# A change to a kernel

A Trainium2 kernel in raw Bass. Each change is traced through the code before it is run; then its result is given, and at the end why.

## The inputs

The reference program's inputs, by name, type and shape:

~~~text
x: float32 [6250, 64]
src: int32 [200000]
dst: int32 [200000]
edge_attr_16: float32 [200000, 16]
edge_attr_32: float32 [200000, 32]
L0_gnn_msg_w1: float32 [3, 144, 64]
L0_gnn_msg_b1: float32 [3, 64]
L0_gnn_msg_w2: float32 [3, 64, 64]
L0_gnn_msg_b2: float32 [3, 64]
L0_gnn_upd_w: float32 [3, 128, 64]
L0_gnn_upd_b: float32 [3, 64]
L1_gnn_W_f: float32 [160, 64]
L1_gnn_b_f: float32 [64]
L1_gnn_W_s: float32 [160, 64]
L1_gnn_b_s: float32 [64]
L1_gnn_gamma: float32 [64]
L1_gnn_beta: float32 [64]
L3_gnn_u: float32 [256, 64]
L3_gnn_W1: float32 [96, 128]
L3_gnn_b1: float32 [128]
L3_gnn_W2: float32 [192, 64]
L3_gnn_b2: float32 [64]
~~~

## The kernel

This version passes the check below. Parts that the changes do not touch are left out, as marked.

~~~python
from contextlib import ExitStack, contextmanager
import concourse.bass as bass
from concourse import mybir
F32 = mybir.dt.float32
I32 = mybir.dt.int32
BF16 = mybir.dt.bfloat16
FP16 = mybir.dt.float16
ALU = mybir.AluOpType
ACT = mybir.ActivationFunctionType
AX = mybir.AxisListType.X
P = 128
N = 6250
E = 200000
D = 64
E16, E32 = 16, 32
# ... lines 16 to 18 left out
NW = -(-N // P)
NPAD = NW * P
LASTW = N - (NW - 1) * P
GT = 4
GE = GT * P
RUNS = (E + (GT - 1) * NW * NW) // GT
NG = -(-(RUNS + NW * (P - 1)) // P)
NG += -NG % 8
NS = NG * GE
NRUN = NG * P
CF = E // P
TAIL = E - P * CF
OC = 8
NOCT = -(-(CF + 1) // OC)
C = NOCT * OC
LAST = CF - (NOCT - 1) * OC
assert 0 <= LAST < OC and TAIL > 0 and NOCT % 2 == 0
WB = 52
PADKEY = 60 * P
assert NW <= WB < PADKEY // P
RW = 56
SRC_F, DST_F, SRC_I, DST_I, HERE, THERE = range(6)
A16, A32 = 6, 6 + E16
# ... lines 42 to 45 left out
FILL = 114
assert (NS // P) % FILL == 0
def build(nc, x, src, dst, ea16, ea32, w1, b1, w2, b2, wu, bu, wf, bf, ws, bs, gamma, beta, v1, c1, v2, c2, out):
    ctx = ExitStack()
    def sb(name, shape, dt=F32):
        return ctx.enter_context(nc.sbuf_tensor(name, shape, dt))
    stage_sems = [[]]
    def sem(name):
        stage_sems[-1].append(nc.alloc_semaphore(name))
        return stage_sems[-1][-1]
    @contextmanager
    def new_stage():
        stage_sems.append([])
        yield
        nc.clear_and_free_semaphores(stage_sems.pop())
        nc.all_engine_barrier()
    def dram(name, shape, dt=F32):
        return nc.dram_tensor(name, shape, dt, kind="Internal").ap()
    with ctx:
        by_src = dram("by_src", [NS, RW])
# ... lines 66 to 71 stand in the diff
        iota_f = sb("iota_f", [P, P])
        iota_b = sb("iota_b", [P, P], BF16)
        ident = sb("ident", [P, P])
        ident_b = sb("ident_b", [P, P], BF16)
# ... lines 76 to 80 left out
        window_of = sb("window_of", [1, 2, 4 * P], I32)
        window_base = sb("window_base", [P, 2, 4 * P])
# ... lines 83 to 104 left out
        banks = [ctx.enter_context(nc.psum_tensor(f"bank{i}", [P, 512], F32)) for i in range(7)]
        bank_bf = ctx.enter_context(nc.psum_tensor("bank_bf", [P, 1024], BF16))
# ... lines 107 to 109 left out
        def then(dve, ins):
            vector_count[0] += 1
            ins.then_inc(vector_step, 1)
            dve.wait_ge(vector_step, vector_count[0])
        def rolling(eng, steps, width, last_lag, tick):
            lead = -(-(width + last_lag) // width)
            whole = steps // width
            def at(i, k):
                def part(lag):
                    s = i * width + (k - lag)
                    if isinstance(i, int) and not 0 <= s < steps:
                        return None
                    return (k - lag) % width, s, i * width + (k - lag + 1), i + ((k - lag) // width + 1)
# ... lines 123 to 130 left out
        def at_least(eng, s, value, scale=1):
            if isinstance(value, int) and value <= 0:
                return
            eng.wait_ge(s, value * scale)
        def by_slot(eng, steps, width, f):
            for h in range(width):
                f(h, 0)
            with eng.Fori(1, steps // width) as i:
                for h in range(width):
                    f(h, i)
            for h in range(steps % width):
                f(h, steps // width)
        order = ExitStack()
        def ob(name, shape, dt=F32):
            return order.enter_context(nc.sbuf_tensor(name, shape, dt))
# ... lines 146 to 150 left out
        hots = [ob(f"hots{k}", [P, 2 * OC, WB], BF16) for k in range(2)]
# ... lines 152 to 164 left out
        before = ob("before", [P, 4, NW])
# ... lines 166 to 171 left out
        fill = ob("fill", [P, FILL, RW])
# ... lines 173 to 187 left out
        filled, filled_dst = sem("filled"), sem("filled_dst")
# ... lines 189 to 196 left out
        with ExitStack() as stack:
# ... lines 198 to 228 left out
            def _(sp):
# ... lines 230 to 234 left out
                def spread(v):
# ... lines 236 to 271 left out
                for o in range(2):
# ... lines 273 to 278 left out
                    sp.dma_start(window_of[:, o, :], window_row[o]).then_inc(windows_out[o], 16)
                    sp.dma_start(window_base[:, o, :], base_row[o].broadcast_to([P, 4 * P])).then_inc(windows_out[o], 16)
                    sp.wait_ge(windows_out[o], 64)
            @block.scalar
# ... lines 283 to 292 stand in the diff
                then(dve, dve.memset(keys_i[0][:, CF:C], PADKEY))
                dve.memset(keys_i[1][:, CF:C], PADKEY).then_inc(keys_in, 1)
                dve.memset(place[:], 0.0)
                then(dve, dve.memset(tables[0][:], 0.0))
# ... lines 297 to 418 left out
        def sort_edges():
            rec = [ob(f"sort_rec{h}", [P, OC, RW]) for h in range(2)]
            st16 = [ob(f"st16_{h}", [P, OC, E16]) for h in range(2)]
            st32 = [ob(f"st32_{h}", [P, OC, E32]) for h in range(2)]
            slots = [ob(f"slots{h}", [P, OC], I32) for h in range(2)]
# ... lines 424 to 427 left out
            here = ob("here", [P, 4, 2])
# ... lines 429 to 444 left out
            def compared(t):
                bank, at, width = blocks[t]
                return same[bank][:, at:at + width]
            with nc.Block() as block:
                @block.sync
                def _(sp):
                    def load(h, i):
                        at_least(sp, copied[h], 4 * i)
                        cols = bass.ds((2 * i + h) * OC, OC)
                        sp.dma_start(st16[h][:], e16_c[:, cols, :]).then_inc(staged[h], 16)
                        sp.dma_start(st32[h][:], e32_c[:, cols, :]).then_inc(staged[h], 16)
# ... lines 456 to 459 left out
                    sp.dma_start(st32[h][0:TAIL, LAST, :], ea32[P * CF:, :]).then_inc(tail_in, 16)
                    sp.wait_ge(tail_in, 32)
                    cols = slice((steps - 1) * OC, (steps - 1) * OC + LAST)
                    sp.dma_start(st16[h][:, 0:LAST, :], e16_c[:, cols, :]).then_inc(staged[h], 16)
# ... lines 464 to 469 stand in the diff
                        act.activation(r[:, :, THERE], ones[:, 0:OC], ACT.Copy, scale=0.0).then_inc(s["constant"], 1)
                    act.wait_ge(s["constant"], 2)
                    def tick(part):
                        if p := part(0):
# ... lines 474 to 476 left out
                            act.activation(hots_t[h][:], bank_bf[0:2 * WB, :], ACT.Copy).then_inc(s["turned_sb"], 1)
                        if p := part(0):
# ... lines 479 to 481 left out
                            cols = bass.ds(st * OC, OC)
                            act.activation(rec[h][:, :, A16:A16 + E16], st16[h][:], ACT.Copy).then_inc(copied[h], 1)
                            act.activation(rec[h][:, :, A32:A32 + E32], st32[h][:], ACT.Copy).then_inc(copied[h], 1)
                            act.activation(rec[h][:, :, SRC_F:DST_F + 1], both_f[:, cols, :], ACT.Copy).then_inc(copied[h], 1)
# ... lines 486 to 573 left out
                    def tick(part):
                        if p := part(0):
                            h, st, n, nth = p
                            at_least(dve, s["hots_turned"], n - 2)
                            at_least(dve, s["picked"], 2 * (n - 2))
                            window_hots(dve, hots[h], st * OC).then_inc(s["hots_ready"], 1)
                        if p := part(1):
                            h, st, n, nth = p
                            for u in range(2):
                                grow(n, u)
                                rank_low(h, n, u)
                                pick(h, n, u)
                                settle(h, n, nth, u)
                    rolling(dve, steps, 2, 1, tick)
                @block.tensor
                def _(pe):
                    def tick(part):
# ... lines 591 to 598 left out
                        if p := part(0):
                            h, st, n, nth = p
                            pe.wait_ge(s["turned_sb"], n)
                            for u in range(2):
# ... lines 603 to 610 left out
                                cols = hots_t[h][:, 4 * u * P:4 * (u + 1) * P]
                                for t in range(4):
                                    to, width = compared(t), (t + 1) * P
                                    pe.matmul(to, lhsT=cols[:, t * P:width], rhs=cols[:, 0:width], start=True, stop=False,
                                              skip_group_check=True)
# ... lines 616 to 620 left out
                                for c in range(4):
                                    for q in range(2):
                                        last = pe.matmul(looked[u][:, c * 2 * NW:(c + 1) * 2 * NW],
                                                         lhsT=cols[0:WB, c * P:(c + 1) * P],
                                                         rhs=tables[u][:, q, :, :].rearrange("p o w -> p (o w)"),
# ... lines 626 to 631 stand in the diff
            steps = NG // MG
            rec = [ob(f"move_rec{h}", [P, MG, GT * RW]) for h in range(W)]
            ids_i = ob("run_ids_i", [P, MG], I32)
            spare = ob("spare", [P, MG])
# ... lines 636 to 642 stand in the diff
            runs_out = by_dst.rearrange("(r j) f -> r (j f)", j=GT)
            with nc.Block() as block:
                @block.sync
                def _(sp):
                    def load(h, i):
                        at_least(sp, moved[h], 16 * MG * i)
# ... lines 649 to 654 stand in the diff
                    def write(h, i):
# ... lines 656 to 661 stand in the diff
                                out=runs_out, out_offset=bass.IndirectOffsetOnAxis(ap=target[h][:, g:g + 1], axis=0),
                                in_=rec[h][:, g, :], in_offset=None).then_inc(moved[h], 16)
                    pool.wait_ge(filled_dst, 16 * (NS // P // FILL))
                    by_slot(pool, steps, W, write)
                    for h in range(W):
                        pool.wait_ge(moved[h], 16 * MG * len(range(h, steps, W)))
                @block.vector
                def _(dve):
                    dve.wait_ge(s["ids"], 1)
                    then(dve, dve.tensor_copy(spare[:], ids_i[:]))
                    def aim(h, i):
                        n = i * W + h + 1
                        dve.wait_ge(rec_in[h], 16 * (i + 1))
                        at_least(dve, s["aimed"], n - 1)
                        at_least(dve, s["next"], n - 1)
                        dve.scalar_tensor_tensor(out=past[:], in0=rec[h][:, :, SRC_F], scalar=0.0, in1=spare[:],
                                                 op0=ALU.is_lt, op1=ALU.mult).then_inc(s["past"], 1)
                        dve.tensor_copy(here[:], rec[h][:, :, HERE].bitcast(I32)).then_inc(s["here"], 1)
                        dve.tensor_scalar(rec[h][:, :, THERE].bitcast(I32), spare[:], float(-NRUN), None,
                                          ALU.add).then_inc(s["noted"], 1)
                        dve.wait_ge(s["past"], n)
                        dve.wait_ge(s["here"], n)
# ... lines 684 to 689 stand in the diff
            sort_edges()
        with new_stage():
            move_runs()
        order.close()
        far_rows = sb("far_rows", [P, WC, 2 * D])
        NEARB = sb("NEARB", [P, NW, 3, 2 * D], BF16)
        ACC2 = sb("ACC2", [P, NW, E32 + 1])
        NEAR = sb("NEAR", [P, NW, 2 * D])
        ACC = sb("ACC", [P, NW, D])
        H = sb("H", [P, NW, D])
# ... lines 700 to 702 left out
        S = NEAR[:, :, 0:D]
# ... lines 704 to 729 left out
        def split(dve, rows, width):
            for q in range(3):
                then(dve, dve.tensor_copy(NEARB[:, :, q, 0:width], rows))
                if q < 2:
                    then(dve, dve.tensor_tensor(rows, rows, NEARB[:, :, q, 0:width], ALU.subtract))
# ... lines 735 to 737 left out
                def _(dve):
                    steps(dve)
                @block.scalar
                def _(act):
                    take_roots(act)
        def linear(name, weight, width, k_rows, near, near_width, far=None):
            staged, turned = sem(name + "_staged"), sem(name + "_turned")
            turned_in, product, taken = sem(name + "_turned_in"), sem(name + "_product"), sem(name + "_taken")
            far_ready, far_out = sem(name + "_far_ready"), sem(name + "_far_out")
# ... lines 747 to 751 left out
            with nc.Block() as block:
                @block.vector
                def _(dve):
                    def put(i, n, first):
                        if not first:
                            dve.wait_ge(turned, i)
                        dve.tensor_copy(stage[:, :, 0:D], H[:, bass.ds(i * WC, WC), :]).then_inc(staged, 1)
                        if both == 2:
                            dve.tensor_copy(stage[:, :, D:], ACC[:, bass.ds(i * WC, WC), :]).then_inc(staged, 1)
                    put(0, 1, True)
                    with dve.Fori(1, NWC) as i:
                        put(i, i + 1, False)
# ... lines 764 to 781 left out
                def _(act):
                    def go(i, n, first):
# ... lines 784 to 790 left out
                        for q, (a, b) in enumerate(parts):
                            rows = banks[2 + q][:, 0:(b - a) * width].rearrange("p (j f) -> p j f", f=width)
# ... lines 793 to 801 left out
                if far is not None:
                    @block.sync
                    def _(sp):
                        rows = far.rearrange("(w p) f -> p w f", p=P)
                        with sp.Fori(0, NWC) as i:
                            sp.wait_ge(far_ready, (i + 1) * len(parts))
                            sp.dma_start(rows[:, bass.ds(i * WC, WC), :],
                                         far_rows[:, :, 0:far_width]).then_inc(far_out, 16)
                        sp.wait_ge(far_out, 16 * NWC)
        act_mark = sb("act_mark", [P, 1])
        bn = sb("bn", [P, 3, D])
        edge = ExitStack()
        WG = 4
        W2 = 8
        def eb(name, shape, dt=F32, slots=1):
            return [edge.enter_context(nc.sbuf_tensor(f"{name}{h}", shape, dt)) for h in range(slots)]
        rec = eb("rec", [P, 2, GT, RW], F32, WG)
        far_in = eb("far_in", [P, 2 * GT, D], F32, WG)
        onehot = eb("onehot", [P, 2 * GT, P], BF16, WG)
        onehot_t = eb("onehot_t", [P, 2 * GT, P], BF16)
        key_in = eb("key_in", [P, 2 * GT, 4], BF16)
        e_flat = eb("e_flat", [P, P])
        e_t = eb("e_t", [P, P], F32, 2)
        z, = eb("z", [P, 2 * GT, D])
        zz, = eb("zz", [P, 2 * GT, D])
        zr, = eb("zr", [P, 2 * GT, D])
        zr_t, = eb("zr_t", [P, GT, P])
        biased, = eb("biased", [P, 2 * GT, D])
        v, = eb("v", [P, 2 * GT, D])
# ... lines 831 to 853 stand in the diff
                "key_ready", "onehot_ready", "e_ready", "turned", "turned_sb", "h_ps", "z_ready", "square1", "sum1",
                "var1", "root1", "relu_ready", "relu_turned", "relu_t", "v_ps", "bias_ready", "epsvar", "v_ready",
                "square2", "sum2", "var2", "root2", "rec2", "m_ready", "piece0", "rest", "piece1", "piece2", "acc_ps",
                "acc_first", "acc_added")}
            rec_in = [sem(f"rec_in{h}_l{l}") for h in range(WG)]
            far_ready = [sem(f"far_ready{h}_l{l}") for h in range(WG)]
            BE, BH, BR, BV, BA = banks[1], banks[2], banks[3], banks[4], banks[5]
            BO = bank_bf
            with nc.Block() as block:
                @block.sync
                def _(sp):
                    def load(h, i):
                        st = i * WG + h
                        at_least(sp, s["onehot_ready"], st - WG + 1)
                        at_least(sp, s["e_ready"], st - WG + 1)
                        at_least(sp, s["z_ready"], st - WG + 1)
                        sp.dma_start(rec[h][:].rearrange("p g j f -> p g (j f)"),
                                     slot_rows[0][:, bass.ds(2 * st, 2), :]).then_inc(rec_in[h], 16)
                    by_slot(sp, steps, WG, load)
                @block.gpsimd
                def _(pool):
                    def gather(h, i):
                        pool.wait_ge(rec_in[h], 16 * (i + 1))
                        at_least(pool, s["z_ready"], i * WG + h - WG + 1)
                        pool.sem_inc(turn, 1)
                        for t in range(2 * GT):
                            pool.indirect_dma_start(
                                out=far_in[h][:, t, :], out_offset=None, in_=table,
                                in_offset=bass.IndirectOffsetOnAxis(
                                    ap=rec[h][:, t // GT, t % GT, SRC_I:SRC_I + 1].bitcast(I32), axis=0),
                            ).then_inc(far_ready[h], 16)
                    by_slot(pool, steps, WG, gather)
                @block.vector
                def _(dve):
                    def tick(part):
# ... lines 889 to 1067 left out
        def arrived(eng, dma_sems, h, nth, parts=1):
            eng.wait_ge(dma_sems[h], nth * 16 * parts)
        def gate_pass():
# ... lines 1071 to 1076 left out
            BH, BA = [banks[2], banks[3]], [banks[4], banks[5]]
# ... lines 1078 to 1089 left out
            with nc.Block() as block:
                @block.sync
                def _(sp):
                    def load(h, i):
                        st = i * W2 + h
                        at_least(sp, s["onehot_ready"], st - W2 + 1)
                        at_least(sp, s["e_ready"], st - W2 + 1)
                        at_least(sp, s["z_ready"], st - W2 + 1)
                        sp.dma_start(recb[h].rearrange("p j f -> p (j f)"),
                                     slot_rows[1][:, bass.ds(st, 1), :].rearrange("p a f -> p (a f)")
                                     ).then_inc(rec_in[h], 16)
                    by_slot(sp, steps, W2, load)
                @block.gpsimd
                def _(pool):
                    def gather(h, i):
                        pool.wait_ge(rec_in[h], 16 * (i + 1))
                        at_least(pool, s["z_ready"], i * W2 + (h - 4 + 1))
                        pool.sem_inc(turn, 1)
                        for t in range(GT):
                            pool.indirect_dma_start(
                                out=far_in[h % 4][:, 2 * t:2 * t + 2, :].rearrange("p t f -> p (t f)"), out_offset=None,
                                in_=table2, in_offset=bass.IndirectOffsetOnAxis(
                                    ap=recb[h][:, t, DST_I:DST_I + 1].bitcast(I32), axis=0)).then_inc(far_ready[h], 16)
                    by_slot(pool, steps, W2, gather)
# ... lines 1114 to 1164 left out
                            dve.tensor_tensor(row, row, BA[h % 2][:, 0:D], ALU.add).then_inc(s["acc_added"], 1)
# ... lines 1166 to 1203 left out
                def _(pe):
                    def tick(part):
# ... lines 1206 to 1210 left out
                        if p := part(1):
# ... lines 1212 to 1215 left out
                            bank = BH[h % 2]
# ... lines 1217 to 1223 left out
                        if p := part(0):
                            h, st, n, nth = p
                            pe.wait_ge(s["e_ready"], n)
                            at_least(pe, s["turned_sb"], n - 2)
                            pe.transpose(BE[h % 2], e_flat[0][:], ident[:])
                            pe.wait_ge(s["onehot_ready"], n)
                            for t in range(GT):
# ... lines 1231 to 1242 stand in the diff
                def _(sp):
                    def load(h, i):
                        st = i * WG + h
                        at_least(sp, s["acc_ps"], st - WG + 1)
                        sp.dma_start(rec[h][:].rearrange("p g j f -> p g (j f)"),
                                     slot_rows[0][:, bass.ds(2 * st, 2), :]).then_inc(rec_in[h], 16)
                    by_slot(sp, steps, WG, load)
                @block.gpsimd
                def _(pool):
                    def gather(h, i):
# ... lines 1253 to 1264 stand in the diff
                    def tick(part):
                        if p := part(0):
# ... lines 1267 to 1280 stand in the diff
                                 for g in range(2)]
                            dve.wait_ge(s["acc_ps"], n)
                            for g in range(2):
                                row = ACC[:, bass.ds(w[g], 1), :].rearrange("p a f -> p (a f)")
                                mark = s["acc_added" if g else "acc_first"]
                                dve.tensor_tensor(row, row, banks[2 * (h % 2)][:, g * D:(g + 1) * D], ALU.add).then_inc(mark, 1)
                                dve.wait_ge(mark, n)
                                if with_edges:
                                    row = ACC2[:, bass.ds(w[g], 1), :].rearrange("p a f -> p (a f)")
                                    mark = s["acc2_added" if g else "acc2_first"]
                                    dve.tensor_tensor(row, row, banks[2 * (h % 2) + 1][:, g * EW:(g + 1) * EW], ALU.add).then_inc(mark, 1)
                                    dve.wait_ge(mark, n)
                    rolling(dve, steps, WG, 2, tick)
                @block.tensor
                def _(pe):
# ... lines 1296 to 1314 stand in the diff
        for l in range(LAYERS):
            with new_stage():
                linear(f"tables{l}", wtab[:, l, :], 2 * D, D, NEAR, D, table)
            def before_edges(dve, l=l):
                then(dve, dve.tensor_tensor(S, S, over(biases[:, l, :]), ALU.add))
                split(dve, S, D)
# ... lines 1321 to 1337 left out
        def before_gate(dve):
            then(dve, dve.tensor_tensor(
                NEAR[:], NEAR[:], gate_bias[:].rearrange("p k f -> p (k f)").rearrange("p (a f) -> p a f", a=1)
                .broadcast_to([P, NW, 2 * D]), ALU.add))
            split(dve, NEAR[:], 2 * D)
            then(dve, dve.memset(ACC[:], 0.0))
        node_block(before_gate)
# ... lines 1345 to 1355 stand in the diff
                for n in range(2):
                    pe.wait_ge(bn_asked, n + 1)
                    pe.matmul(banks[n][:, 0:D], lhsT=ones[:], rhs=bn[:, n, :], start=True, stop=True).then_inc(bn_done, 1)
            @block.vector
            def _(dve):
                dve.tensor_reduce(bn[:, 0, :], ACC[:].rearrange("p w f -> p f w"), AX, ALU.add).then_inc(bn_asked, 1)
# ... lines 1362 to 1366 left out
                dve.tensor_reduce(bn[:, 1, :], S.rearrange("p w f -> p f w"), AX, ALU.add).then_inc(bn_asked, 1)
                dve.wait_ge(bn_done, 2)
                then(dve, dve.tensor_scalar(bn[:, 2, :], banks[1][:, 0:D], 1.0 / N, EPS, ALU.mult, ALU.add))
                root(dve, bn[:, 2, :])
                then(dve, dve.reciprocal(bn[:, 2, :], bn[:, 2, :]))
                then(dve, dve.tensor_tensor(bn[:, 2, :], bn[:, 2, :], gb[:, 0, :], ALU.mult))
                then(dve, dve.tensor_tensor(ACC[:], ACC[:], over(bn[:, 2, :]), ALU.mult))
                then(dve, dve.tensor_tensor(ACC[:], ACC[:], over(gb[:, 1, :]), ALU.add))
# ... lines 1375 to 1405 stand in the diff
        out_done = sem("out_done")
        stage2 = sb("stage2", [P, WC, E32 + 1])
        stage2_t = sb("stage2_t", [E32 + 1, WC, P])
        acc_t = sb("acc_t", [D, WC, P])
        hidden_t = sb("hidden_t", [P, WC, P])
        HALVES = [(0, 4), (4, WC)]
        EW = E32 + 1
        with nc.Block() as block:
            @block.vector
            def _(dve):
                def put(i, n, first):
                    if not first:
                        dve.wait_ge(turned, i)
                        dve.wait_ge(turned2, i)
                    dve.tensor_copy(stage[:, :, 0:D], H[:, bass.ds(i * WC, WC), :]).then_inc(staged, 1)
                    dve.tensor_copy(stage[:, :, D:], ACC[:, bass.ds(i * WC, WC), :]).then_inc(staged, 1)
                    dve.tensor_copy(stage2[:], ACC2[:, bass.ds(i * WC, WC), :]).then_inc(staged, 1)
                    dve.wait_ge(product, n)
                    dve.tensor_tensor(S[:, bass.ds(i * WC, WC), :], X[:, bass.ds(i * WC, WC), :],
                                      banks[6][:, 0:WC * D].rearrange("p (j f) -> p j f", f=D),
                                      ALU.add).then_inc(summed, 1)
# ... lines 1427 to 1459 left out
            def _(act):
                with act.Fori(0, NWC) as i:
                    n = i + 1
                    act.wait_ge(turned, n)
                    act.wait_ge(turned2, n)
                    for q, (a, b) in enumerate(HALVES):
                        act.activation(stage_t[0:D, a:b, :].rearrange("p j f -> p (j f)"),
                                       banks[q][0:D, 0:(b - a) * P], ACT.Copy).then_inc(turned_in, 1)
                        act.activation(acc_t[:, a:b, :].rearrange("p j f -> p (j f)"),
                                       banks[q][D:P, 0:(b - a) * P], ACT.Copy).then_inc(turned_in, 1)
                        act.activation(stage2_t[:, a:b, :].rearrange("p j f -> p (j f)"),
                                       banks[2 + q][0:EW, 0:(b - a) * P], ACT.Copy).then_inc(turned_in, 1)
                    act.wait_ge(hidden, n)
                    for q, (a, b) in enumerate(HALVES):
                        act.activation(hidden_t[:, a:b, :].rearrange("p j f -> p (j f)"),
                                       banks[4 + q][:, 0:(b - a) * P], ACT.Copy).then_inc(hidden_in, 1)
            @block.sync
            def _(sp):
# ... lines 1478 to 1484 stand in the diff
def kernel(**inputs):
    import numpy as _np
    import concourse.bacc as _bacc
    from concourse import mybir as _mybir
# ... lines 1489 to 1499 left out
~~~

## The check

Each version is built for the chip and then run in the instruction-level simulator with its race detector on. The run must end, and the outputs must be finite and agree with the reference within bounds. A version can fail by a data race, a semaphore race, a deadlock, NaN or inf, wrong values, a read of memory that it has not written, or a refusal by the build. The simulator fills memory that was never written with NaN and refuses most reads of bytes that still belong to an earlier tile.

## Change 1, to the kernel above

~~~diff
--- before.py
+++ after.py
@@ -66,6 +66,8 @@
         by_dst = dram("by_dst", [2 * NS, RW])
         table = dram("table", [NPAD, D])
         table2 = dram("table2", [NPAD, 2 * D])
+        src_hots_t = dram("src_hots_t", [NG * P, GE], BF16)
+        spread = dram("spread", [NRUN, GT * 3 * D], BF16)
         base_row = [dram(f"base_row{k}", [1, 4 * P]) for k in range(2)]
         window_row = [dram(f"window_row{k}", [1, 4 * P], I32) for k in range(2)]
         X = sb("X", [P, NW, D])
@@ -283,10 +285,9 @@
             def _(act):
                 rows = NS // P
                 act.wait_ge(fill_ready, 1)
-                for target, done in ((by_src, filled), (by_dst[0:NS, :], filled_dst)):
-                    for k in range(rows // FILL):
-                        act.dma_start(target.rearrange("(p r) f -> p r f", p=P)[:, k * FILL:(k + 1) * FILL, :],
-                                      fill[:]).then_inc(done, 16)
+                for k in range(rows // FILL):
+                    act.dma_start(by_src.rearrange("(p r) f -> p r f", p=P)[:, k * FILL:(k + 1) * FILL, :],
+                                  fill[:]).then_inc(filled, 16)
                 act.wait_ge(filled, 16 * (rows // FILL))
             @block.vector
             def _(dve):
@@ -464,6 +465,9 @@
                     sp.dma_start(st32[h][:, 0:LAST, :], e32_c[:, cols, :]).then_inc(staged[h], 16)
                 @block.scalar
                 def _(act):
+                    for k in range(NS // P // FILL):
+                        act.dma_start(by_dst[0:NS, :].rearrange("(p r) f -> p r f", p=P)[:, k * FILL:(k + 1) * FILL, :],
+                                      fill[:]).then_inc(filled_dst, 16)
                     for r in rec:
                         act.activation(r[:, :, ONE], ones[:, 0:OC], ACT.Copy)
                         act.activation(r[:, :, NIL], ones[:, 0:OC], ACT.Copy, scale=0.0)
@@ -626,6 +630,15 @@
                                                          start=q == 0, stop=q == 1, skip_group_check=True)
                                 last.then_inc(s["looked"], 1)
                     rolling(pe, steps, 2, 0, tick)
+        def keys_in_window(dve, to, keys, order_, first, groups):
+            n = groups * GT
+            base = window_base[:, order_, bass.ds(first, groups)].rearrange("p (g a b) -> p g a b", a=1, b=1)
+            return dve.tensor_tensor(to[:, 0:n, :].rearrange("p (g j) c -> p g j c", g=groups), keys,
+                                     base.broadcast_to([P, groups, GT, 4]), ALU.subtract)
+        def one_hots(dve, to, key, n):
+            cols = iota_b[:].rearrange("p (a q c) -> p a q c", a=1, c=4).broadcast_to([P, n, P // 4, 4])
+            keys = key[:, 0:n, :].rearrange("p t (a c) -> p t a c", a=1).broadcast_to([P, n, P // 4, 4])
+            return dve.tensor_tensor(to[:, 0:n, :].rearrange("p t (q c) -> p t q c", c=4), cols, keys, ALU.is_equal)
         def move_runs():
             MG = 4
             W = 4
@@ -636,7 +649,13 @@
             past = ob("past", [P, MG])
             here = ob("here_f", [P, MG])
             target = [ob(f"target{h}", [P, MG], I32) for h in range(W)]
-            s = {n: sem(f"move_{n}") for n in ("ids", "past", "here", "noted", "aimed", "next")}
+            key_in = ob("move_key_in", [P, MG * GT, 4], BF16)
+            hot = [ob(f"move_hot{k}", [P, 2 * GT, P], BF16) for k in range(2)]
+            hot_t = [ob(f"move_hot_t{k}", [P, 2, GE], BF16) for k in range(2)]
+            turned = [bank_bf[:], banks[6][:].bitcast(BF16)]
+            s = {n: sem(f"move_{n}") for n in ("ids", "past", "here", "noted", "aimed", "next", "key", "hot",
+                                               "turned", "hot_t")}
+            written = [sem(f"move_written{k}") for k in range(2)]
             rec_in = [sem(f"move_rec_in{h}") for h in range(W)]
             moved = [sem(f"moved{h}") for h in range(W)]
             runs_in = by_src.rearrange("(g p j) f -> p g (j f)", p=P, j=GT)
@@ -649,6 +668,27 @@
                         sp.dma_start(rec[h][:], runs_in[:, bass.ds((i * W + h) * MG, MG), :]).then_inc(rec_in[h], 16)
                     by_slot(sp, steps, W, load)
                     block_weights(sp)
+                @block.scalar
+                def _(act):
+                    def put(k, i):
+                        act.wait_ge(s["turned"], 2 * i + k + 1)
+                        at_least(act, written[k], 16 * i)
+                        act.activation(hot_t[k][:].rearrange("p g s -> p (g s)"), turned[k], ACT.Copy).then_inc(s["hot_t"], 1)
+                        act.wait_ge(s["hot_t"], 2 * i + k + 1)
+                        act.dma_start(src_hots_t.rearrange("(g p) s -> p g s", p=P)[:, bass.ds(2 * (2 * i + k), 2), :],
+                                      hot_t[k][:]).then_inc(written[k], 16)
+                    by_slot(act, NG // 2, 2, put)
+                    for k in range(2):
+                        act.wait_ge(written[k], 16 * (NG // 4))
+                @block.tensor
+                def _(pe):
+                    def turn_hot(k, i):
+                        pe.wait_ge(s["hot"], 2 * i + k + 1)
+                        at_least(pe, s["hot_t"], 2 * i + k - 1)
+                        for t in range(2 * GT):
+                            last = pe.transpose(turned[k][:, t * P:(t + 1) * P], hot[k][:, t, :], ident_b[:])
+                        last.then_inc(s["turned"], 1)
+                    by_slot(pe, NG // 2, 2, turn_hot)
                 @block.gpsimd
                 def _(pool):
                     pool.iota(ids_i[:], pattern=[[P, MG]], base=NRUN, channel_multiplier=1).then_inc(s["ids"], 1)
@@ -656,6 +696,7 @@
                         n = i * W + h + 1
                         pool.wait_ge(s["noted"], n)
                         pool.wait_ge(s["aimed"], n)
+                        pool.wait_ge(s["key"], n)
                         pool.sem_inc(turn, 1)
                         for g in range(MG):
                             pool.indirect_dma_start(
@@ -684,6 +725,13 @@
                         dve.tensor_tensor(target[h][:], here[:], past[:], ALU.add).then_inc(s["aimed"], 1)
                         dve.wait_ge(s["noted"], n)
                         dve.tensor_scalar(spare[:], spare[:], float(MG * P), None, ALU.add).then_inc(s["next"], 1)
+                        at_least(dve, s["hot"], 2 * (n - 1))
+                        keys_in_window(dve, key_in, rec[h][:].rearrange("p g (j f) -> p g j f", j=GT)[
+                            :, :, :, SRC_F:SRC_F + 1].broadcast_to([P, MG, GT, 4]), 1, (n - 1) * MG, MG).then_inc(s["key"], 1)
+                        dve.wait_ge(s["key"], n)
+                        for k in range(2):
+                            at_least(dve, s["turned"], 2 * (n - 2) + k + 1)
+                            one_hots(dve, hot[k], key_in[:, 2 * GT * k:2 * GT * (k + 1), :], 2 * GT).then_inc(s["hot"], 1)
                     by_slot(dve, steps, W, aim)
                     centre_weights(dve)
         with new_stage():
@@ -831,23 +879,12 @@
         vv, = eb("vv", [P, 2 * GT, D])
         pieces = [eb(f"pieces{k}_", [P, 2 * GT, D], BF16)[0] for k in range(3)]
         stat = eb("stat", [P, 6, 2 * GT], F32, WG)
-        key_f32, = eb("key_f32", [P, 2 * GT])
-        hot_f32 = eb("hot_f32", [P, 2 * GT, P], F32, 2)
         slot_rows = {0: by_dst[0:NS, :].rearrange("(g p j) f -> p g (j f)", p=P, j=GT),
                      1: by_src.rearrange("(g p j) f -> p g (j f)", p=P, j=GT)}
         def per_tile(x_, n, width):
             return x_.rearrange("p (t a) -> p t a", a=1).broadcast_to([P, n, width])
         def flat(x_):
             return x_[:].rearrange("p t f -> p (t f)")
-        def keys_in_window(dve, to, keys, order_, first, groups):
-            n = groups * GT
-            base = window_base[:, order_, bass.ds(first, groups)].rearrange("p (g a b) -> p g a b", a=1, b=1)
-            return dve.tensor_tensor(to[:, 0:n, :].rearrange("p (g j) c -> p g j c", g=groups), keys,
-                                     base.broadcast_to([P, groups, GT, 4]), ALU.subtract)
-        def one_hots(dve, to, key, n):
-            cols = iota_b[:].rearrange("p (a q c) -> p a q c", a=1, c=4).broadcast_to([P, n, P // 4, 4])
-            keys = key[:, 0:n, :].rearrange("p t (a c) -> p t a c", a=1).broadcast_to([P, n, P // 4, 4])
-            return dve.tensor_tensor(to[:, 0:n, :].rearrange("p t (q c) -> p t q c", c=4), cols, keys, ALU.is_equal)
         def mpnn_pass(l):
             steps = NG // 2
             s = {n: sem(f"{n}_l{l}") for n in (
@@ -1231,12 +1268,85 @@
                                 last = pe.transpose(BO[h % 2][:, t * P:(t + 1) * P], hot[h][:, t, :], ident_b[:])
                             last.then_inc(s["turned"], 1)
                     rolling(pe, steps, W2, 5, tick)
-        def sum_pass(name, with_edges):
+        def spread_pass(name, hots_in, rows_out):
+            steps = NG // 2
+            s = {n: sem(f"{name}_spread_{n}") for n in ("expanded", "act_out", "dve_out")}
+            hot_in = [sem(f"{name}_hot_in{h}") for h in range(WG)]
+            written = [sem(f"{name}_written{h}") for h in range(WG)]
+            pairs = [banks[k][:] for k in range(7)] + [bank_bf[:].bitcast(F32)]
+            hots = src_hots_t.rearrange("(g p) s -> p g s", p=P)
+            rows = spread.rearrange("(g p) f -> p g f", p=P)
+            def pair(h, k):
+                return pairs[4 * (h % 2) + k][:, 0:6 * D]
+            def pair_out(h, k):
+                return flat(rows_out[h])[:, 6 * D * k:6 * D * (k + 1)]
+            with nc.Block() as block:
+                @block.sync
+                def _(sp):
+                    def tick(part):
+                        if p := part(3):
+                            h, st, n, nth = p
+                            sp.wait_ge(s["act_out"], 2 * n)
+                            sp.dma_start(rows[:, bass.ds(2 * st, 1), :], rows_out[h][:, 0:GT, :].rearrange(
+                                "p (a j) f -> p a (j f)", a=1)).then_inc(written[h], 16)
+                            sp.wait_ge(s["dve_out"], 2 * n)
+                            sp.dma_start(rows[:, bass.ds(2 * st + 1, 1), :], rows_out[h][:, GT:, :].rearrange(
+                                "p (a j) f -> p a (j f)", a=1)).then_inc(written[h], 16)
+                        if p := part(0):
+                            h, st, n, nth = p
+                            at_least(sp, s["expanded"], 4 * (n - WG))
+                            sp.dma_start(hots_in[h][:], hots[:, bass.ds(2 * st, 2), :]).then_inc(hot_in[h], 16)
+                    rolling(sp, steps, WG, 3, tick)
+                    for h in range(WG):
+                        sp.wait_ge(written[h], 32 * (steps // WG))
+                @block.tensor
+                def _(pe):
+                    def tick(part):
+                        if p := part(1):
+                            h, st, n, nth = p
+                            w = [pe.value_load(window_of[0:1, 1, bass.ds(2 * st + g, 1)], min_val=0, max_val=NW - 1)
+                                 for g in range(2)]
+                            arrived(pe, hot_in, h, nth)
+                            for k in range(4):
+                                if k < 2:
+                                    at_least(pe, s["act_out"], 2 * (n - 3) + k + 1)
+                                else:
+                                    at_least(pe, s["dve_out"], 2 * (n - 3) + k - 1)
+                                for i in range(2):
+                                    t = 2 * k + i
+                                    last = pe.matmul(pair(h, k)[:, 3 * D * i:3 * D * (i + 1)].rearrange("p (q f) -> p q f", q=3),
+                                                     lhsT=hots_in[h][:, t // GT, (t % GT) * P:(t % GT + 1) * P],
+                                                     rhs=NEARB[:, bass.ds(w[t // GT], 1), :, 0:D].rearrange("p a q f -> p (a q) f"),
+                                                     start=True, stop=True, skip_group_check=True)
+                                last.then_inc(s["expanded"], 1)
+                    rolling(pe, steps, WG, 1, tick)
+                @block.scalar
+                def _(act):
+                    def tick(part):
+                        if p := part(1):
+                            h, st, n, nth = p
+                            at_least(act, written[h], 32 * (nth - 1))
+                            for k in range(2):
+                                act.wait_ge(s["expanded"], 4 * (n - 1) + k + 1)
+                                act.activation(pair_out(h, k), pair(h, k), ACT.Copy).then_inc(s["act_out"], 1)
+                    rolling(act, steps, WG, 1, tick)
+                @block.vector
+                def _(dve):
+                    def tick(part):
+                        if p := part(1):
+                            h, st, n, nth = p
+                            at_least(dve, written[h], 32 * (nth - 1))
+                            for k in range(2, 4):
+                                dve.wait_ge(s["expanded"], 4 * (n - 1) + k + 1)
+                                dve.tensor_copy(pair_out(h, k), pair(h, k)).then_inc(s["dve_out"], 1)
+                    rolling(dve, steps, WG, 1, tick)
+        def sum_pass(name, with_edges, rec, onehot, key_in, rows_out, rest_e, last_e):
             steps = NG // 2
             s = {n: sem(f"{name}_{n}") for n in (
-                "key_ready", "onehot_ready", "acc_ps", "acc_first", "acc_added", "acc2_first", "acc2_added")}
+                "key_ready", "onehot_ready", "acc_ps", "acc_first", "acc_added", "acc2_first", "acc2_added",
+                "rest_e", "last_e")}
             rec_in = [sem(f"{name}_rec_in{h}") for h in range(WG)]
-            far_ready = [sem(f"{name}_far_ready{h}") for h in range(WG)]
+            rows_ready = [sem(f"{name}_rows_ready{h}") for h in range(WG)]
             EW = E32 + 1
             with nc.Block() as block:
                 @block.sync
@@ -1253,12 +1363,12 @@
                         pool.wait_ge(rec_in[h], 16 * (i + 1))
                         at_least(pool, s["acc_ps"], i * WG + h - WG + 1)
                         pool.sem_inc(turn, 1)
-                        for t in range(2 * GT):
+                        for g in range(2):
                             pool.indirect_dma_start(
-                                out=far_in[h][:, t, :], out_offset=None, in_=table,
-                                in_offset=bass.IndirectOffsetOnAxis(
-                                    ap=rec[h][:, t // GT, t % GT, SRC_I:SRC_I + 1].bitcast(I32), axis=0),
-                            ).then_inc(far_ready[h], 16)
+                                out=rows_out[h][:, g * GT:(g + 1) * GT, :].rearrange("p j f -> p (j f)"), out_offset=None,
+                                in_=spread, in_offset=bass.IndirectOffsetOnAxis(
+                                    ap=rec[h][:, g, 0, THERE:THERE + 1].bitcast(I32), axis=0),
+                            ).then_inc(rows_ready[h], 16)
                     by_slot(pool, steps, WG, gather)
                 @block.vector
                 def _(dve):
@@ -1267,14 +1377,22 @@
                             h, st, n, nth = p
                             arrived(dve, rec_in, h, nth)
                             at_least(dve, s["onehot_ready"], n - 1)
-                            base = window_base[:, 0, bass.ds(2 * st, 2)].rearrange("p (g a) -> p g a", a=1)
-                            dve.tensor_tensor(key_f32[:].rearrange("p (g j) -> p g j", g=2), rec[h][:, :, :, DST_F],
-                                              base.broadcast_to([P, 2, GT]), ALU.subtract).then_inc(s["key_ready"], 1)
+                            keys_in_window(dve, key_in[0], rec[h][:, :, :, DST_F:DST_F + 1].broadcast_to([P, 2, GT, 4]),
+                                           0, 2 * st, 2).then_inc(s["key_ready"], 1)
                             dve.wait_ge(s["key_ready"], n)
-                            at_least(dve, s["acc_ps"], n - 2)
-                            dve.tensor_tensor(hot_f32[h % 2][:], iota_f[:].rearrange("p (a n) -> p a n", a=1)
-                                              .broadcast_to([P, 2 * GT, P]), per_tile(key_f32[:], 2 * GT, P),
-                                              ALU.is_equal).then_inc(s["onehot_ready"], 1)
+                            at_least(dve, s["acc_ps"], n - WG)
+                            one_hots(dve, onehot[h], key_in[0], 2 * GT).then_inc(s["onehot_ready"], 1)
+                            if with_edges:
+                                e = rec[h][:, :, :, A32:A32 + E32]
+                                top = rec[h][:].bitcast(BF16)[:, :, :, 2 * A32 + 1:2 * (A32 + E32):2]
+                                at_least(dve, s["last_e"], n - 2)
+                                dve.tensor_tensor(rest_e[h % 2][:].rearrange("p (g j) f -> p g j f", g=2), e, top,
+                                                  ALU.subtract).then_inc(s["rest_e"], 1)
+                                dve.wait_ge(s["rest_e"], n)
+                                at_least(dve, s["acc_ps"], n - 2)
+                                dve.tensor_tensor(last_e[h % 2][:], rest_e[h % 2][:],
+                                                  rest_e[h % 2][:].bitcast(BF16)[:, :, 1:2 * E32:2],
+                                                  ALU.subtract).then_inc(s["last_e"], 1)
                         if p := part(2):
                             h, st, n, nth = p
                             w = [dve.value_load(window_of[0:1, 0, bass.ds(2 * st + g, 1)], min_val=0, max_val=NW - 1)
@@ -1296,19 +1414,32 @@
                     def tick(part):
                         if p := part(1):
                             h, st, n, nth = p
-                            hot = hot_f32[h % 2]
+                            hot = onehot[h]
                             pe.wait_ge(s["onehot_ready"], n)
                             at_least(pe, s["acc2_added" if with_edges else "acc_added"], n - 2)
-                            arrived(pe, rec_in, h, nth)
-                            for g in range(2 if with_edges else 0):
-                                for j in range(GT):
-                                    pe.matmul(banks[2 * (h % 2) + 1][:, g * EW:(g + 1) * EW], lhsT=hot[:, g * GT + j, :],
-                                              rhs=rec[h][:, g, j, A32:A32 + EW], start=(j == 0), stop=(j == GT - 1))
-                            arrived(pe, far_ready, h, nth, 2 * GT)
+                            if with_edges:
+                                arrived(pe, rec_in, h, nth)
+                                pe.wait_ge(s["last_e"], n)
+                                first = rec[h][:].bitcast(BF16)
+                                second = rest_e[h % 2][:].bitcast(BF16)
+                                bank = banks[2 * (h % 2) + 1]
+                                for g in range(2):
+                                    for j in range(GT):
+                                        t, at = g * GT + j, g * EW
+                                        pe.matmul(bank[:, at:at + EW], lhsT=hot[:, t, :],
+                                                  rhs=first[:, g, j, 2 * A32 + 1:2 * (A32 + EW):2],
+                                                  start=(j == 0), stop=False, skip_group_check=True)
+                                        pe.matmul(bank[:, at:at + E32], lhsT=hot[:, t, :], rhs=second[:, t, 1:2 * E32:2],
+                                                  start=False, stop=False, skip_group_check=True)
+                                        pe.matmul(bank[:, at:at + E32], lhsT=hot[:, t, :], rhs=last_e[h % 2][:, t, :],
+                                                  start=False, stop=(j == GT - 1), skip_group_check=True)
+                            arrived(pe, rows_ready, h, nth, 2)
                             for g in range(2):
                                 for j in range(GT):
-                                    last = pe.matmul(banks[2 * (h % 2)][:, g * D:(g + 1) * D], lhsT=hot[:, g * GT + j, :],
-                                                     rhs=far_in[h][:, g * GT + j, :], start=(j == 0), stop=(j == GT - 1))
+                                    for q in range(3):
+                                        last = pe.matmul(banks[2 * (h % 2)][:, g * D:(g + 1) * D], lhsT=hot[:, g * GT + j, :],
+                                                         rhs=rows_out[h][:, g * GT + j, q * D:(q + 1) * D],
+                                                         start=(j == 0 and q == 0), stop=(j == GT - 1 and q == 2))
                             last.then_inc(s["acc_ps"], 1)
                     rolling(pe, steps, WG, 1, tick)
         node_block(lambda dve: norm_relu(dve, H[:], X[:]))
@@ -1345,11 +1476,7 @@
         with new_stage():
             gate_pass()
         bn_asked, bn_done = sem("bn_asked"), sem("bn_done")
-        table_ready, table_out = sem("table_ready"), sem("table_out")
-        def send_state(sp, n):
-            sp.wait_ge(table_ready, n)
-            sp.dma_start(table.rearrange("(w p) f -> p w f", p=P), H[:]).then_inc(table_out, 16)
-            sp.wait_ge(table_out, 16 * n)
+        table_out = sem("table_out")
         with nc.Block() as block:
             @block.tensor
             def _(pe):
@@ -1375,31 +1502,44 @@
                 then(dve, dve.tensor_tensor(ACC[:], ACC[:], H[:], ALU.add))
                 then(dve, dve.tensor_tensor(X[:], X[:], ACC[:], ALU.add))
                 norm_relu(dve, H[:], X[:])
-                dve.memset(ACC[:], 0.0).then_inc(table_ready, 1)
+                then(dve, dve.tensor_copy(S, H[:]))
+                split(dve, S, D)
+                then(dve, dve.memset(ACC[:], 0.0))
             @block.scalar
             def _(act):
                 take_roots(act)
-            @block.sync
-            def _(sp):
-                send_state(sp, 1)
+        edge.close()
+        sums = ExitStack()
+        def ab(name, shape, dt=F32, slots=1):
+            return [sums.enter_context(nc.sbuf_tensor(f"{name}{h}", shape, dt)) for h in range(slots)]
+        hots_in = ab("hots_in", [P, 2, GE], BF16, WG)
+        rows_out = ab("rows_out", [P, 2 * GT, 3 * D], BF16, WG)
+        rec = ab("sum_rec", [P, 2, GT, RW], F32, WG)
+        onehot = ab("sum_onehot", [P, 2 * GT, P], BF16, WG)
+        key_in = ab("sum_key_in", [P, 2 * GT, 4], BF16)
+        rest_e = ab("rest_e", [P, 2 * GT, E32], F32, 2)
+        last_e = ab("last_e", [P, 2 * GT, E32], BF16, 2)
         with new_stage():
-            sum_pass("sum", False)
+            spread_pass("sum", hots_in, rows_out)
+        with new_stage():
+            sum_pass("sum", False, rec, onehot, key_in, rows_out, rest_e, last_e)
         with nc.Block() as block:
             @block.vector
             def _(dve):
                 then(dve, dve.tensor_tensor(X[:], X[:], ACC[:], ALU.add))
                 norm_relu(dve, H[:], X[:])
                 then(dve, dve.memset(ACC2[:], 0.0))
-                dve.memset(ACC[:], 0.0).then_inc(table_ready, 1)
+                then(dve, dve.tensor_copy(S, H[:]))
+                split(dve, S, D)
+                then(dve, dve.memset(ACC[:], 0.0))
             @block.scalar
             def _(act):
                 take_roots(act)
-            @block.sync
-            def _(sp):
-                send_state(sp, 2)
         with new_stage():
-            sum_pass("last", True)
-        edge.close()
+            spread_pass("last", hots_in, rows_out)
+        with new_stage():
+            sum_pass("last", True, rec, onehot, key_in, rows_out, rest_e, last_e)
+        sums.close()
         staged, turned, turned_in = sem("out_staged"), sem("out_turned"), sem("out_turned_in")
         turned2, turned2_in = sem("out_turned2"), sem("out_turned2_in")
         hidden, hidden_in, product, summed = sem("out_hidden"), sem("out_hidden_in"), sem("out_product"), sem("out_summed")
@@ -1478,7 +1618,7 @@
                 sp.wait_ge(out_done, 1)
                 sp.dma_start(out[0:(NW - 1) * P, :].rearrange("(w p) f -> p w f", p=P), S[:, 0:NW - 1, :]).then_inc(table_out, 16)
                 sp.dma_start(out[(NW - 1) * P:, :], S[0:LASTW, NW - 1, :]).then_inc(table_out, 16)
-                sp.wait_ge(table_out, 64)
+                sp.wait_ge(table_out, 32)
 _INS = ['x', 'src', 'dst', 'edge_attr_16', 'edge_attr_32', 'L0_gnn_msg_w1', 'L0_gnn_msg_b1', 'L0_gnn_msg_w2',
         'L0_gnn_msg_b2', 'L0_gnn_upd_w', 'L0_gnn_upd_b', 'L1_gnn_W_f', 'L1_gnn_b_f', 'L1_gnn_W_s', 'L1_gnn_b_s',
         'L1_gnn_gamma', 'L1_gnn_beta', 'L3_gnn_W1', 'L3_gnn_b1', 'L3_gnn_W2', 'L3_gnn_b2']
~~~

### Trace

1. Hunks in order.
 - Two DRAM buffers are added: `src_hots_t` [NG*P, GE] BF16 and `spread` [NRUN, 768] BF16.
 - The fill of `by_dst` moves from the first block's scalar queue to the scalar queue of `sort_edges`, still on `filled_dst`.
 - `keys_in_window` and `one_hots` move ahead of `move_runs`.
 - `move_runs` gains `key_in`, `hot`, `hot_t`, `turned` (`bank_bf` and `banks[6]` as BF16), semaphores `key`, `hot`, `turned`, `hot_t`, `written`, an ACT stream, a PE stream and a Pool wait.
 - `key_f32` and `hot_f32` go away.
 - `spread_pass` is new and uses all eight banks.
 - `sum_pass` gathers from `spread`, uses BF16 one-hots, and splits the edge features through `rest_e` and `last_e`.
 - The state sends and `table_ready` go away. The blocks fill `NEARB` with `split`. `edge.close()` comes earlier, and `sums` is a new stack.
 - The last wait becomes 32.

2. Sizes. NW = 49, RUNS = 207203 // 4 = 51800, and NG = 454 rounded up to 456. NS = 233472, NRUN = 58368, and NS // P = 1824 = 16 * 114. `move_runs` has 114 steps of 4 groups; 114 = 28*4 + 2, so two tail calls. The pair passes have 228 steps, and 228 = 57*4.

3. Moved fill: 16 DMAs add 256 to `filled_dst`. Pool waits for `16 * (NS // P // FILL)` = 256 before it scatters into `by_dst`. `fill` sits on `order`, which closes after `move_runs`, and ACT waited for `fill_ready` in the earlier block. Closed by the Pool wait.

4. `move_runs`, DVE to PE. For n = 1, `hot` ends at 2; PE pair 0 waits for 1 and pair 1 for 2. Before step n overwrites `hot[k]`, DVE waits for `turned` at 2(n-2)+k+1, which is exactly the count after pair 2(n-2)+k. For n = 1 that is at most 0 and is skipped; for n = 114 and k = 1 it is 226. `key_in` is rewritten after `hot` reaches 2(n-1), so both reads of it are complete.

5. `move_runs`, PE to ACT to DRAM. PE waits for `hot_t` at 2i+k-1 before it reuses `turned[k]`. ACT waits for `written[k]` at 16*i before it rewrites `hot_t[k]`, and for its own `hot_t` count before it issues the DMA. Both end at 16*114, the final wait. PE and ACT can work at once only on different banks. Could `rec[h]` be reloaded while the key subtraction reads it? The load waits for `moved[h]`, and the scatter now waits for `pool.wait_ge(s["key"], n)`, so no.

6. Contents of `src_hots_t`: `hot[:, t, :]` has the run on partitions and the node on columns. Its transpose puts the node on partitions and the run at t*128+p, which `hot_t` [P, 2, GE] splits into group and slot. `spread_pass` takes `(t % GT) * P` of group `t // GT` as `lhsT`. The layouts agree.

7. `spread_pass` banks. Step n uses pairs 4*(h%2)+k, so its predecessor is n-2. PE waits for `act_out` at 2(n-3)+k+1 or `dve_out` at 2(n-3)+k-1, the exact counts. The two matmuls of a bank each stand alone with `start=True`; the second clears bits but not data, as the Trainium skill's PSUM page states. An output of 384 fp32 columns fits one bank.

8. `spread_pass` buffers. The reload of `hots_in[h]` waits for `expanded` at 4(n-4). `rows_out[h]` is rewritten only after `written[h]` reaches 32(nth-1). Can the two DMAs on `written[h]` fool DVE's wait? The next write in that slot waits for `act_out`, which ACT gives only after seeing the same 32(nth-1), so every earlier increment has landed. The end is 32*57 per slot. No cycle: the SP write of step s-3 comes before load s and needs only loads already issued.

9. Gather: `spread` row index is `rec[h][:, g, 0, THERE:THERE + 1]`. `move_runs` writes there `spare` minus NRUN, the run's place in `by_src`, and `spread` is laid out in that order. The index in unfilled runs comes from `fill`, whose contents are left out. Two DMAs of 16 match `arrived(pe, rows_ready, h, nth, 2)` = 32.

10. Space: `sums` holds 8192 + 12288 + 7168 + 8192 + 64 + 2048 + 1024 = 38976 bytes per partition. The listed part of `edge` (`rec` 7168, `far_in` 8192, `onehot` 8192, `onehot_t` 2048, `z` to `vv` about 14 KiB, `pieces` 3072) already exceeds that. `move_runs` adds about 8.1 KiB to a total that cannot be formed.

11. `sum_pass` slices: `2 * A32 + 1` = 45 to 110 by 2 gives 33 high halves, ending with one column after the edge features. `rest_e` viewed as BF16 has 64 columns, and 1:64:2 gives 32. The remainders fit 16 and then 8 significant bits, so three BF16 terms are exact. The g = 0 group is complete before g = 1 issues its `start=True` in the same bank.

12. One-hots: `onehot[h]` has four slots and DVE waits for `acc_ps` at n - WG. This matches. `last_e[h % 2]` has two slots; its write follows `at_least(dve, s["acc_ps"], n - 2)`, so PE has finished step n-2. This closes too.

13. `rest_e[h % 2]` also has two slots. Its readers are DVE's second subtraction and, through `second = rest_e[h % 2][:].bitcast(BF16)`, PE's middle matmul `rhs=second[:, t, 1:2 * E32:2]`. The write for step n waits only for `at_least(dve, s["last_e"], n - 2)`. That is DVE's own counter and covers only the DVE reader. The `acc_ps` wait at n - 2 comes after this write.

14. Does another wait cover the PE reader? In tick order DVE runs part(0) of step n and then part(2) of step n-2. Before the write at n = 5, the latest part(2) was for step 2, so the `dve.wait_ge(s["acc_ps"], n)` there shows 2. PE's reads for step 3, in the same slot 0, are complete only at `acc_ps` = 3. `acc_ps` at n - WG is 1. `rec_in` comes from a load that waited for `acc_ps` at 1. `onehot_ready` and `rest_e` are DVE's own.

15. So on step 5 DVE may write `rest_e[0]` while PE still reads it for step 3. PE's step 3 waits for `onehot_ready`, `acc2_added` at 1, `rec_in` and `last_e` at 3; none of these holds back DVE's step 5. The same gap stays in the loop (n = 100 knows 97 and needs 98) and at n = 228. No count transitively orders it.

16. Remaining places: the final `table_out` count is two DMAs, 32, since both `send_state` DMAs are gone. `NEARB` is written by `split(dve, S, D)` with waits before the block ends. The one-column tail of the edge group never gets `stop=True`; the Trainium skill gives `last_mm` no effect, and `skip_group_check` is set.

17. Weighing: one definite gap was found, the `rest_e` overwrite against PE's read in `sum_pass("last", True)`; nothing orders it on any schedule. The other handshakes close. Forecast: the race detector reports a data race on `rest_e`.

Verdict before the run: it fails with a data race (chance of passing: 6 in 100).

### Result

The version failed with a data race.

~~~text
RaceCondition: Single-core race (core 0)
WRITE(rest_e0) without proper synchronization with prior op READ(rest_e0) which is PE instruction #81439, but this WRITE is only synchronized with PE instructions through #81437.
Prior Instruction I-21379 :  PE Matmult out=[dt.float32@bank1_set:[[512, 128], [1, 32]]] in=[dt.bfloat16@rest_e0_set+1:[[512, 128], [2, 32]], dt.bfloat16@sum_onehot0_set:[[1024, 128], [1, 128]]] start_tensor_calc=False stop_tensor_calc=False tile_size=(128, 128) tile_position=(0, 0) 
Current Instruction I-20568 : DVE TensorTensor wait:S[last_last_e]>=1 out=[dt.float32@rest_e0_set:[[256, 128], [1, 256]]] in=[dt.float32@sum_rec2_set+22:[[448, 128], [56, 8], [1, 32]], dt.bfloat16@sum_rec2_set+45:[[896, 128], [112, 8], [2, 32]]] op=AluOpType.subtract  update:S[last_rest_e]++1
~~~

## Trying a fix

Steps 13 to 15 found it. `last_last_e>=1` with `sum_rec2` makes this DVE write step 3; the PE read (#81439, `sum_onehot0`, bank1) is step 1's middle matmul, and DVE is ordered only through #81437. The `acc_ps` wait at n - 2 must precede the `rest_e` subtraction.

~~~diff
--- before.py
+++ after.py
@@ -1387,8 +1387,8 @@
                                 top = rec[h][:].bitcast(BF16)[:, :, :, 2 * A32 + 1:2 * (A32 + E32):2]
                                 at_least(dve, s["last_e"], n - 2)
+                                at_least(dve, s["acc_ps"], n - 2)
                                 dve.tensor_tensor(rest_e[h % 2][:].rearrange("p (g j) f -> p g j f", g=2), e, top,
                                                   ALU.subtract).then_inc(s["rest_e"], 1)
                                 dve.wait_ge(s["rest_e"], n)
-                                at_least(dve, s["acc_ps"], n - 2)
                                 dve.tensor_tensor(last_e[h % 2][:], rest_e[h % 2][:],
                                                   rest_e[h % 2][:].bitcast(BF16)[:, :, 1:2 * E32:2],
~~~

`acc_ps` at n - 2 follows every matmul of step n - 2, so both the `rest_e` and the `last_e` overwrites come after PE's reads. No cycle arises: PE step n - 2 needs `acc2_added` at n - 4, which DVE gave in an earlier tick. No count or buffer changes. What remains is a fault hidden later in the `last` pass or in the output, such as the edge column without `stop=True`. Chance of passing: 88 in 100.

The patched version passed the check.

The run confirms that the `rest_e` race is gone and that nothing it hid fails in this check; the patched version was not run on a chip. The patch cures the fault and keeps the whole change. It gives up the overlap of DVE's first subtraction for step n with PE's matmuls of step n - 2. The `last_e` wait left before it is now redundant, since PE met it first. The printed lines show no other place to mend.

## Why change 1 failed

The deciding rule, from the code, is that a slot may be rewritten only when every earlier read of it is ordered before the rewrite, directly or through a chain of waits, and a wait protects only what comes after it. Before the change there was no `rest_e`: PE read the edge features straight from `rec[h]`, whose reload waits for `acc_ps`, and `hot_f32` was rewritten only after `acc_ps` at n - 2.

A chip is exposed too (not run): the Trainium skill's architecture page says engines run in parallel and order only through semaphores, so PE may read step 3's remainders for step 1.

The trace in hindsight. The forecast was right, and by the real cause. Steps 13 and 14 decided it: PE is named as the second reader, and the waits before the write that could count PE's progress are tested. Their counts recompute: at n = 5 DVE knows `acc_ps` 2 and needs 3; at n = 100, 97 against 98. The message shows an earlier instance, step 3 against step 1, where none is known and 1 is needed; n = 5 was an example. Step 9 rested on the left-out contents of `fill`, and step 10 could form no total for `move_runs`. The patched version's pass settles the simulator's view of the other handshakes, the `THERE` indices and space; on the chip they are not run. No second fault showed.

To carry over. When a change adds a double-buffered intermediate that feeds both its producer's engine and another engine, check that some wait before the rewrite covers the other engine's reads, directly or through a chain of waits. The producer's own semaphore does not do so by itself, and a suitable wait placed after the write protects only what follows it.
